# A change to a kernel

A Trainium2 kernel in Tile for eight cores. Each change is traced through the code before it is run; then its result is given, and at the end why.

## The inputs

From the reference program:

~~~python
kernel_name = 'mk_seq_preln_d1_jaxref_r8_adc419'
~~~

The reference program's inputs, by name, type and shape, before any split over the cores:

~~~text
L0_attn_x: bfloat16 [32, 256, 128]
L0_attn_W_in: bfloat16 [128, 512]
L0_attn_W_delta: bfloat16 [256, 256]
L0_attn_b_delta: bfloat16 [256]
L0_attn_W_B: bfloat16 [256, 16]
L0_attn_W_C: bfloat16 [256, 16]
L0_attn_A_log: bfloat16 [256, 16]
L0_attn_D_param: bfloat16 [256]
L0_attn_W_out: bfloat16 [256, 128]
L0_ffn_Wg: bfloat16 [8, 128]
L0_ffn_routing_bias: bfloat16 [8]
L0_ffn_W1: bfloat16 [8, 341, 128]
L0_ffn_W2: bfloat16 [8, 341, 128]
L0_ffn_W3: bfloat16 [8, 128, 341]
L0_ffn_Ws1: bfloat16 [341, 128]
L0_ffn_Ws2: bfloat16 [341, 128]
L0_ffn_Ws3: bfloat16 [128, 341]
~~~

## The kernel

This version passes the check below.

~~~python
from contextlib import ExitStack
from concourse import mybir
import concourse.bass as bass
from concourse.masks import make_identity
A = mybir.AluOpType
F = mybir.ActivationFunctionType
BF = mybir.dt.bfloat16
F32 = mybir.dt.float32
FR = mybir.dt.float32r
T = 256
W = 512
N = 16
H = 341
E = 8
HN = (128, 128, 85)
AXES = ("core_a", "core_b", "hbm")
def input_shard_spec():
    s = (AXES, None, None)
    return {"L0_attn_x": s, "L0_ffn_W1": s, "L0_ffn_W2": s, "L0_ffn_W3": s}
def kernel(tc, ins, outs):
    nc = tc.nc
    V, S, P, G, Q = nc.vector, nc.scalar, nc.tensor, nc.gpsimd, nc.sync
    out = outs[0][:, :, :]
    ins = {k: v[tuple(slice(None) for _ in v.shape)] for k, v in ins.items()}
    x = ins["L0_attn_x"]
    with ExitStack() as st:
        en = st.enter_context
        cst = en(tc.sbuf_pool(name="const", bufs=1))
        w1 = en(tc.sbuf_pool(name="w1", bufs=1))
        w2 = en(tc.sbuf_pool(name="w2", bufs=2))
        w3 = en(tc.sbuf_pool(name="w3", bufs=3))
        w4 = en(tc.sbuf_pool(name="w4", bufs=4))
        w6 = en(tc.sbuf_pool(name="w6", bufs=6))
        dr = en(tc.tile_pool(name="dr", bufs=1, space=bass.MemoryType.DRAM))
        pd = en(tc.psum_pool(name="pd", bufs=3))
        py = en(tc.psum_pool(name="py", bufs=1))
        ph = en(tc.psum_pool(name="ph", bufs=2))
        po = en(tc.psum_pool(name="po", bufs=1))
        en(tc.manual_schedule(engines={mybir.EngineType.Activation, mybir.EngineType.PE, mybir.EngineType.DVE, mybir.EngineType.Pool}))
        wall = cst.tile([128, 8, 9 * 128], BF, name="wall")
        every = [dr.tile([8, 128, 256], BF, name=f"every{b}") for b in range(4)]
        cc = en(tc.collective(replica_groups=[list(range(8))], shared_outs=[wall[:]] + [t[:, :, :] for t in every], sems=5))
        x_sb = cst.tile([128, 4, 2, 128], BF, name="x_sb")
        winb = cst.tile([128, 512], BF, name="winb")
        alog = cst.tile([128, 2, N], BF, name="alog")
        wdel = cst.tile([128, 2, 256], FR, name="wdel")
        wb = cst.tile([128, 2, N], FR, name="wb")
        wc = cst.tile([128, 2, N], FR, name="wc")
        bdf = cst.tile([128, 2], F32, name="bdf")
        dpf = cst.tile([128, 2], F32, name="dpf")
        wout = cst.tile([128, 2, 128], BF, name="wout")
        wg = cst.tile([8, 128], BF, name="wg")
        rb = cst.tile([128, E], BF, name="rb")
        xv = x.rearrange("b (p c) d -> p b c d", c=2)
        Q.dma_start(out=x_sb[:, 0:2], in_=xv[:, 0:2])
        S.dma_start(out=winb[:], in_=ins["L0_attn_W_in"])
        Q.dma_start(out=alog[:], in_=ins["L0_attn_A_log"].rearrange("(k p) n -> p k n", p=128))
        Q.dma_start(out=x_sb[:, 2:4], in_=xv[:, 2:4])
        ident = cst.tile([128, 128], BF, name="ident")
        make_identity(nc, ident[:])
        G.dma_start(out=wdel[:], in_=ins["L0_attn_W_delta"].rearrange("(k p) n -> p k n", p=128))
        G.dma_start(out=wb[:], in_=ins["L0_attn_W_B"].rearrange("(k p) n -> p k n", p=128))
        def late_loads():
            with nc.allow_non_contiguous_dma(reason="small"):
                G.dma_start(out=bdf[:], in_=ins["L0_attn_b_delta"].rearrange("(k p) -> p k", p=128))
                G.dma_start(out=wc[:], in_=ins["L0_attn_W_C"].rearrange("(k p) n -> p k n", p=128))
                G.dma_start(out=dpf[:], in_=ins["L0_attn_D_param"].rearrange("(k p) -> p k", p=128))
        raws = []
        for sfx in ("W", "Ws"):
            r1 = cst.tile([128, 3, 128], BF, name="r1" + sfx)
            r2 = cst.tile([128, 3, 128], BF, name="r2" + sfx)
            r3 = cst.tile([128, H], BF, name="r3" + sfx)
            g1, g2, g3 = [ins[f"L0_ffn_W{i}"][0] if sfx == "W" else ins[f"L0_ffn_Ws{i}"] for i in (1, 2, 3)]
            for r, g in ((r1, g1), (r2, g2)):
                Q.dma_start(out=r[:, 0:2, :], in_=g[0:256, :].rearrange("(j p) d -> p j d", p=128))
                Q.dma_start(out=r[0:85, 2, :], in_=g[256:341, :])
            Q.dma_start(out=r3[:], in_=g3)
            raws.append((r1, r2, r3))
        Q.dma_start(out=wout[:], in_=ins["L0_attn_W_out"].rearrange("(k p) n -> p k n", p=128))
        Q.dma_start(out=wg[:], in_=ins["L0_ffn_Wg"])
        Q.dma_start(out=rb[:], in_=ins["L0_ffn_routing_bias"].unsqueeze(0).broadcast_to([128, E]))
        warm = ph.tile([128, 512], F32, tag="h", name="hb")
        for _ in range(44):
            P.matmul(warm[:, 0:128], lhsT=ident[:], rhs=ident[:], start=True, stop=True)
        mhalf = cst.tile([128, 8], F32, name="mhalf")
        V.memset(mhalf[:], -0.5)
        identR = cst.tile([128, 128], FR, name="identR")
        V.tensor_copy(identR[:], ident[:])
        win = cst.tile([128, 512], FR, name="win")
        V.tensor_scalar(win[:], winb[:], 0.5, None, A.mult)
        af = cst.tile([128, 2, N], F32, name="af")
        S.activation(af[:], alog[:], F.Exp)
        V.tensor_scalar(af[:], af[:], -1.0, None, A.mult)
        ND = 6
        dAs = [cst.tile([128, 2, 2, T], F32, name=f"dA{i}") for i in range(ND)]
        for t in dAs:
            V.memset(t[:, :, :, 0:1], 0.0)
        def layernorm(xin, dst, tg):
            sts = w2.tile([128, 4, 6], F32, tag="st" + tg, name="sts")
            mv = w2.tile([128, 4, 2], F32, tag="mv" + tg, name="mv")
            for c in range(4):
                V.bn_stats(sts[:, c, :], xin[:, c, :])
            for c in range(4):
                V.bn_aggr(mv[:, c, :], sts[:, c, :])
            rs = w2.tile([128, 4], F32, tag="rs" + tg, name="rs")
            G.tensor_scalar(rs[:], mv[:, :, 1], 1e-5, None, A.add)
            G.tensor_tensor(rs[:], rs[:], mhalf[:, 0:4], A.pow)
            yield
            yield
            for c in range(4):
                V.tensor_scalar(dst[:, c, :], xin[:, c, :], mv[:, c, 0:1], rs[:, c:c + 1], A.subtract, A.mult)
        uT = [cst.tile([128, 2, W], FR, name=f"uT{p}") for p in range(2)]
        rT = [cst.tile([128, 2, W], BF, name=f"rT{p}") for p in range(2)]
        xnT = [cst.tile([128, W], FR, name=f"xnT{p}") for p in range(2)]
        def hbank(dt=F32, n=512):
            return ph.tile([128, n], dt, tag="h", name="hb")
        def norm1(p):
            xn = w1.tile([128, 4, 128], FR, name="xn")
            yield from layernorm(x_sb[:, 2 * p:2 * p + 2].rearrange("p b c d -> p (b c) d"), xn, "a")
            pt = hbank(FR)
            for c in range(4):
                P.transpose(pt[:, c * 128:(c + 1) * 128], xn[:, c, :], identR[:])
            yield
            dst, src = xnT[p][:].rearrange("d (b p c) -> d b c p", b=2, c=2), pt[:].rearrange("d (b c p) -> d b c p", b=2, c=2)
            V.tensor_copy(dst, src)
            yield
        def inproj(p, col, k):
            pu = hbank()
            P.matmul(pu[:], lhsT=win[:, col + k * 128:col + (k + 1) * 128], rhs=xnT[p][:], start=True, stop=True)
            return pu
        def gated_tanh(p, dst, col):
            for k in range(2):
                pu = inproj(p, col, k)
                th = w2.tile([128, W], F32, name="th")
                S.activation(th[:], pu[:], F.Tanh)
                yield
                V.scalar_tensor_tensor(dst[p][:, k, :], th[:], 1.0, pu[:], A.add, A.mult)
                yield
        dl = [None, None]
        duT = [None, None]
        btok = [None, None]
        du = [None, None]
        cdr = dr.tile([2, N, W], F32, name="cdr")
        def delta_m(p, m):
            if m == 0:
                dl[p] = w1.tile([128, 2, W], F32, tag=f"dl{p}", name="dl")
            pdl = hbank()
            for k in range(2):
                P.matmul(pdl[:], lhsT=wdel[:, k, m * 128:(m + 1) * 128], rhs=uT[p][:, k, :], start=k == 0, stop=k == 1)
            S.activation(dl[p][:, m, :], pdl[:], F.Softplus, bias=bdf[:, m:m + 1])
        def du_mul(p, m):
            if m == 0:
                du[p] = w1.tile([128, 2, W], FR, name="du")
                duT[p] = w1.tile([128, 4, 256], FR, tag=f"duT{p}", name="duT")
            V.tensor_tensor(du[p][:, m, :], dl[p][:, m, :], uT[p][:, m, :], A.mult)
        def du_tr(p, m):
            pt = hbank(FR)
            for c in range(4):
                P.transpose(pt[:, c * 128:(c + 1) * 128], du[p][:, m, c * 128:(c + 1) * 128], identR[:])
            return pt
        def du_evac(p, m, pt, on_act):
            dst, src = duT[p][:, :, m * 128:(m + 1) * 128], pt[:].rearrange("p (c d) -> p c d", c=4)
            if on_act:
                S.activation(dst, src, F.Copy)
            else:
                V.tensor_copy(dst, src)
        def delta_fin(p):
            for m in range(2):
                du_mul(p, m)
                yield
                pt = du_tr(p, m)
                yield
                du_evac(p, m, pt, True)
                yield
        def bproj(p):
            btok[p] = w1.tile([128, 4, N], F32, tag=f"btok{p}", name="btok")
            pbc = hbank()
            for c in range(4):
                for k in range(2):
                    P.matmul(pbc[:, c * N:(c + 1) * N], lhsT=uT[p][:, k, c * 128:(c + 1) * 128], rhs=wb[:, k, :], start=k == 0, stop=k == 1)
            yield
            if p == 0:
                V.tensor_copy(btok[p][:], pbc[:, 0:4 * N].rearrange("p (c n) -> p c n", c=4))
            else:
                S.activation(btok[p][:], pbc[:, 0:4 * N].rearrange("p (c n) -> p c n", c=4), F.Copy)
            yield
        def cproj(p):
            pcc = hbank()
            for k in range(2):
                P.matmul(pcc[0:N, :], lhsT=wc[:, k, :], rhs=uT[p][:, k, :], start=k == 0, stop=k == 1)
            yield
            ctmp = w1.tile([N, W], F32, name="ctmp")
            S.activation(ctmp[:], pcc[0:N, :], F.Copy)
            Q.dma_start(out=cdr[p], in_=ctmp[:])
            yield
        Ds = {}
        Cs = {}
        def diag(D, p, q, c0, c1, n0, n1):
            cs, ns = c1 - c0, n1 - n0
            G.affine_select(out=D[:, c0:c1, n0:n1, :], in_=btok[p][:, c0:c1, q * 4 + n0:q * 4 + n1].unsqueeze(3).broadcast_to([128, cs, ns, 128]),
                            compare_op=A.is_equal, fill=0.0, base=0, pattern=[[0, cs], [0, ns], [-1, 128]], channel_multiplier=1)
        def makeD(p, q):
            D = w2.tile([128, 4, 4, 128], FR, name="D")
            for n in range(4):
                Ds[p, q * 4 + n] = D
            if p * 4 + q == 0:
                for n in (0, 2):
                    for c in (0, 2):
                        diag(D, p, q, c, c + 2, n, n + 2)
                        yield
            elif p * 4 + q < 7:
                diag(D, p, q, 0, 3, 0, 4)
                yield
                for n in range(4):
                    S.activation(D[:, 3, n, :], ident[:], F.Copy, scale=btok[p][:, 3, q * 4 + n:q * 4 + n + 1])
                    if n % 2:
                        yield
            else:
                diag(D, p, q, 0, 2, 0, 4)
                yield
                diag(D, p, q, 2, 4, 0, 4)
                yield
        def loadC(p, i):
            C = w6.tile([128, 2, W], F32, name="C")
            Q.dma_start(out=C[:], in_=cdr[p, i * 2:(i + 1) * 2].unsqueeze(0).broadcast_to([128, 2, W]))
            Cs[p, i] = C
        def directC(p, i):
            C = w6.tile([128, 2, W], F32, name="C")
            for n in range(2):
                pc = hbank()
                for k in range(2):
                    P.matmul(pc[:], lhsT=wc[:, k, 2 * i + n:2 * i + n + 1].broadcast_to([128, 128]), rhs=uT[p][:, k, :], start=k == 0, stop=k == 1)
                S.activation(C[:, n, :], pc[:], F.Copy)
            Cs[p, i] = C
        x1 = [cst.tile([128, 4, 128], F32, name=f"x1{p}") for p in range(2)]
        xn2T = [cst.tile([128, W], BF, name=f"xn2T{p}") for p in range(2)]
        xws = [None, None]
        dAt = {}
        ecnt = [0]
        def exps(k):
            p, np_, m = k // 16, k % 16 // 2, k % 2
            dA = dAs[k % ND]
            for s_ in range(2):
                n = 2 * np_ + s_
                S.activation(dA[:, :, s_, 1:T], dl[p][:, m, :].rearrange("p (b t) -> p b t", b=2)[:, :, 1:T], F.Exp, scale=af[:, m, n:n + 1])
            dAt[k] = dA
        pbs = {}
        def idx(i):
            return i // 4, i // 2 % 2, i % 2
        def dbu(p, i):
            np_, m, b = idx(i)
            n = 2 * np_
            pb = pd.tile([128, W], F32, name="pb", tag="pb")
            for c in range(2):
                cc_ = 2 * b + c
                P.matmul(pb[:].rearrange("p (s t) -> p s t", s=2)[:, :, c * 128:(c + 1) * 128], lhsT=duT[p][:, cc_, m * 128:(m + 1) * 128],
                         rhs=Ds[p, n][:, cc_, n % 4:n % 4 + 2, :], start=True, stop=True)
            pbs[p, i] = pb
        yps = {}
        prs = {}
        DMUL = (3, 18, 30)
        def scan(p, i):
            np_, m, b = idx(i)
            hs = w4.tile([128, W], F32, name="hs")
            pr = w6.tile([128, W], FR, name="pr")
            V.tensor_tensor_scan(hs[:], dAt[p * 16 + i // 2][:, b].rearrange("p s t -> p (s t)"), pbs[p, i][:], 0.0, A.mult, A.add)
            (V if p * 32 + i in DMUL else G).tensor_tensor(pr[:].rearrange("p (s t) -> p s t", s=2), hs[:].rearrange("p (s t) -> p s t", s=2), Cs[p, np_][:, :, b * T:(b + 1) * T], A.mult)
            prs[p, i] = pr
        def ysum(p, i):
            np_, m, b = idx(i)
            if np_ == 0 and b == 0:
                yps[p, m] = py.tile([128, W], F32, tag=f"y{m}", name="yp")
                P.matmul(yps[p, m][:], lhsT=diagd[:, m, :], rhs=uT[p][:, m, :], start=True, stop=False, skip_group_check=True)
            for s_ in range(2):
                P.matmul(yps[p, m][:, b * T:(b + 1) * T], lhsT=identR[:], rhs=prs[p, i][:, s_ * T:(s_ + 1) * T], start=False,
                         stop=np_ == N // 2 - 1 and s_ == 1, skip_group_check=True)
        def bank(p, dt=F32, n=512):
            return py.tile([128, n], dt, name="yp", tag="y1") if p else hbank(dt, n)
        def post(p):
            yg = w1.tile([128, 2, W], BF, name="yg")
            for m in range(2):
                V.tensor_tensor(yg[:, m, :], yps[p, m][:], rT[p][:, m, :], A.mult)
                yield
            pa = bank(p)
            for b in range(2):
                for c in range(2):
                    for m in range(2):
                        P.matmul(pa[:, (2 * b + c) * 128:(2 * b + c + 1) * 128], lhsT=yg[:, m, b * T:(b + 1) * T].rearrange("d (p c) -> d c p", c=2)[:, c, :], rhs=wout[:, m, :], start=m == 0, stop=m == 1)
            yield
            V.tensor_tensor(x1[p][:], pa[:].rearrange("p (c d) -> p c d", c=4), x_sb[:, 2 * p:2 * p + 2].rearrange("p b c d -> p (b c) d"), A.add)
            xn2 = w1.tile([128, 4, 128], BF, name="xn2")
            yield from layernorm(x1[p], xn2, "b")
            yield
            pt = bank(p, BF, 1024)
            for c in range(4):
                P.transpose(pt[:, c * 128:(c + 1) * 128], xn2[:, c, :], ident[:])
            yield
            S.activation(xn2T[p][:], pt[:, 0:W], F.Copy)
            yield
        wts = [None, None]
        def router(p):
            pg = bank(p)
            for c in range(4):
                P.matmul(pg[:, c * E:(c + 1) * E], lhsT=xn2T[p][:, c * 128:(c + 1) * 128], rhs=wgT[:], start=True, stop=True)
            yield
            gate = w2.tile([128, 4, E], F32, name="gate")
            V.tensor_tensor(gate[:], pg[:, 0:4 * E].rearrange("p (c e) -> p c e", c=4), rb[:].unsqueeze(1).broadcast_to([128, 4, E]), A.add)
            top = w2.tile([128, 4, 8], F32, name="top")
            mk = w2.tile([128, 4, E], F32, name="mk")
            ex = w2.tile([128, 4, E], F32, name="ex")
            sm = w2.tile([128, 4], F32, name="sm")
            wt = w2.tile([128, 4, E], BF, name="wt")
            for c in range(4):
                V.max(top[:, c, :], gate[:, c, :])
            V.tensor_tensor(ex[:], gate[:], top[:, :, 0:1].broadcast_to([128, 4, E]), A.subtract)
            if p == 0:
                S.activation(ex[:], ex[:], F.Exp)
            else:
                S.activation(ex[:], ex[:], F.Tanh, scale=0.5)
                dn = w2.tile([128, 4, E], F32, name="dn")
                V.tensor_scalar(dn[:], ex[:], -1.0, 1.0, A.mult, A.add)
                V.reciprocal(dn[:], dn[:])
                V.scalar_tensor_tensor(ex[:], ex[:], 1.0, dn[:], A.add, A.mult)
            V.tensor_tensor(mk[:], gate[:], top[:, :, 3:4].broadcast_to([128, 4, E]), A.is_ge)
            yield
            V.tensor_tensor(ex[:], ex[:], mk[:], A.mult)
            V.tensor_reduce(sm[:], ex[:], mybir.AxisListType.X, A.add)
            V.reciprocal(sm[:], sm[:])
            V.tensor_tensor(wt[:], ex[:], sm[:].unsqueeze(2).broadcast_to([128, 4, E]), A.mult)
            wts[p] = wt
            xws[p] = w1.tile([128, E, W], BF, tag="xw", name="xw")
            yield
        def xw_pe(p, e):
            pw = hbank()
            for c in range(4):
                P.matmul(pw[:, c * 128:(c + 1) * 128], lhsT=wts[p][:, c, e:e + 1].broadcast_to([128, 128]), rhs=ident[:], start=True, stop=True)
            return pw
        def xw_dve(p, e, pw):
            V.tensor_tensor(xws[p][:, e, :], pw[:], xn2T[p][:], A.mult)
        ops = [None, None]
        UN = [(e, j) for e in (8, 0, 1, 2, 3, 4, 5, 6, 7) for j in range(3)]
        h12 = {}
        gts = {}
        def wview(e):
            return (wall[:, e, :] if e < E else shT[:]).rearrange("p (k h) -> p k h", h=128)
        def f_h(p, u, alt=False):
            e, j = UN[u]
            M = HN[j]
            wv = wview(e)
            p1 = hbank()
            P.matmul(p1[0:M, :], lhsT=wv[:, j, 0:M], rhs=xn2T[p][:], start=True, stop=True)
            p2 = hbank()
            P.matmul(p2[0:M, :], lhsT=wv[:, 3 + j, 0:M], rhs=(xws[p][:, e, :] if e < E else xn2T[p][:]), start=True, stop=True)
            h12[p, u] = (p1, p2)
        sgs = {}
        def f_act(p, u):
            M = HN[UN[u][1]]
            sg = w6.tile([128, W], BF, name="sg")
            S.activation(sg[0:M, :], h12[p, u][0][0:M, :], F.Silu)
            h2 = w4.tile([128, W], BF, name="h2")
            S.activation(h2[0:M, :], h12[p, u][1][0:M, :], F.Copy)
            sgs[p, u] = (sg, h2)
        def f_mul(p, u):
            M = HN[UN[u][1]]
            gt = w4.tile([128, W], BF, name="gt")
            V.tensor_tensor(gt[0:M, :], sgs[p, u][0][0:M, :], sgs[p, u][1][0:M, :], A.mult)
            gts[p, u] = gt
        def f_out(p, u):
            e, j = UN[u]
            M = HN[j]
            if u == 0:
                ops[p] = po.tile([128, 512], F32, name="op")
            for c in range(4):
                P.matmul(ops[p][:, c * 128:(c + 1) * 128], lhsT=gts[p, u][0:M, c * 128:(c + 1) * 128], rhs=wview(e)[0:M, 6 + j, :],
                         start=u == 0 and c == 0, stop=u == len(UN) - 1 and c == 3, skip_group_check=True)
        def finish(p, b, op):
            bb = 2 * p + b
            y = w1.tile([128, 2, 128], BF, tag=f"yo{bb}", name="y")
            V.tensor_tensor(y[:], op.rearrange("p (c d) -> p c d", c=2), x1[p][:, 2 * b:2 * b + 2, :], A.add)
            inc = cc.remote_dma_broadcast_einops(every[bb][:, :, :], y[:].rearrange("p c d -> p (c d)"), remote_sem=cc.sems[1 + bb], repeat="R p f -> S R p f")
            cc.wait_inc(cc.sems[1 + bb], inc, acquire=[every[bb][:, :, :]])
            Q.dma_start(out=out.rearrange("(r b) (p c) d -> b r p (c d)", r=8, c=2)[bb], in_=every[bb][:, :, :])
        mine = cst.tile([128, 9 * 128], BF, name="mine")
        shT = cst.tile([128, 9 * 128], BF, name="shT")
        def prep(dst, rr):
            r1, r2, r3 = rr
            for i, r in enumerate((r1, r2)):
                pt = hbank(BF, 1024)
                for j in range(3):
                    P.transpose(pt[:, j * 128:j * 128 + HN[j]], r[0:HN[j], j, :], ident[0:HN[j], 0:HN[j]])
                yield
                S.activation(dst[:, i * 384:i * 384 + H], pt[:, 0:H], F.Copy)
                yield
            pt = hbank(BF, 1024)
            for j in range(3):
                P.transpose(pt[0:HN[j], j * 128:(j + 1) * 128], r3[:, j * 128:j * 128 + HN[j]], ident[:])
            yield
            S.activation(dst[:, 768:1024], pt[:, 0:256], F.Copy)
            S.activation(dst[0:85, 1024:1152], pt[0:85, 256:384], F.Copy)
            yield
        def send_weights():
            inc = cc.remote_dma_broadcast_einops(wall[:], mine[:], remote_sem=cc.sems[0], repeat="R p f -> S p R f")
            cc.wait_inc(cc.sems[0], inc, acquire=[wall[:]])
            yield
        def run(g):
            for _ in g:
                pass
        def chain(*gs):
            for g in gs:
                yield from g
        for t in (mine, shT):
            V.memset(t[64:128, 8 * 128:], 0.0)
            V.memset(t[:, 341:384], 0.0)
            V.memset(t[:, 384 + 341:768], 0.0)
        gen = norm1(0)
        gen1 = norm1(1)
        next(gen)
        late_loads()
        run(gen)
        next(gen1)
        run(gated_tanh(0, uT, 0))
        next(gen1)
        next(gen1)
        delta_m(0, 0)
        delta_m(0, 1)
        gb = bproj(0)
        next(gb)
        du_mul(0, 0)
        run(gb)
        gD = makeD(0, 0)
        run(gen1)
        du_mul(0, 1)
        pt0 = du_tr(0, 0)
        du_evac(0, 0, pt0, False)
        pt1 = du_tr(0, 1)
        run(gD)
        exps(0)
        du_evac(0, 1, pt1, True)
        dbu(0, 0)
        dbu(0, 1)
        exps(1)
        directC(0, 0)
        run(cproj(0))
        for i in range(1, 4):
            loadC(0, i)
        diagd = cst.tile([128, 2, 128], FR, name="diagd")
        wgT = cst.tile([128, E], BF, name="wgT")
        def diag_skip():
            for k in range(2):
                V.tensor_scalar(diagd[:, k, :], ident[:], dpf[:, k:k + 1], None, A.mult)
            yield
        def gateT():
            pt = hbank(BF, 1024)
            P.transpose(pt[:, 0:E], wg[:], ident[0:8, 0:8])
            yield
            S.activation(wgT[:], pt[:, 0:E], F.Copy)
            yield
        burst = [False]
        def phase1():
            burst[0] = True
            yield
            for p, dst, col in ((1, uT, 0), (0, rT, 256), (1, rT, 256)):
                for k in range(2):
                    pu = inproj(p, col, k)
                    S.activation(dst[p][:, k, :], pu[:], F.Silu, scale=2.0)
                yield
            delta_m(1, 0)
            delta_m(1, 1)
            burst[0] = False
            yield
        def idle(k):
            for _ in range(k):
                yield
        def loads(p, lst):
            for i in lst:
                loadC(p, i)
            yield
        def xw_all(p):
            prev = None
            for e in range(E):
                pw = xw_pe(p, e)
                wb_ = w2.tile([128, W], BF, name="wbc")
                S.activation(wb_[:], pw[:], F.Copy)
                if prev is not None:
                    xw_dve(p, *prev)
                prev = (e, wb_)
                yield
            xw_dve(p, *prev)
            yield
        t0 = chain(diag_skip(), idle(7), phase1(), bproj(1), cproj(1), delta_fin(1), loads(1, range(2)), prep(mine, raws[0]),
                   send_weights(), gateT(), prep(shT, raws[1]))
        t1 = chain(post(0), router(0), xw_all(0))
        fq = []
        fu = [0]
        F0 = 52
        def ffn_step(p, k, g=None):
            new = list(range(fu[0], min(fu[0] + k, len(UN))))
            fu[0] += len(new)
            for u in new:
                f_h(p, u)
                f_act(p, u)
            if g is not None:
                g()
            if len(fq) >= 2:
                for u in fq[-2]:
                    f_out(p, u)
            if fq:
                for u in fq[-1]:
                    f_mul(p, u)
            fq.append(new)
        YL = 3
        e = 2
        gDs = [makeD(q // 4, q % 4) for q in range(1, 8)]
        nxt = 4
        for g in range(64):
            if not burst[0] and e < min(32, g // 2 + ND):
                exps(e)
                e += 1
            if g % 2 == 0 and nxt < 16 and (nxt < 8 or g >= 22):
                if (nxt // 8, nxt % 8) not in Cs:
                    loadC(nxt // 8, nxt % 8)
                nxt += 1
            q = (g + 2) // 8
            if (g + 2) % 8 < 4 and 0 < (g + 2) // 8 + 1 and q < 7:
                next(gDs[q], None)
                if (g + 2) % 8 == 3:
                    run(gDs[q])
            if g == F0:
                run(t1)
            def mid(g=g):
                if g + 2 < 64:
                    dbu((g + 2) // 32, (g + 2) % 32)
                scan(g // 32, g % 32)
                if g >= YL:
                    ysum((g - YL) // 32, (g - YL) % 32)
            if g >= F0:
                ffn_step(0, 1, mid)
            else:
                mid()
            next(t0, None)
            if g >= 33:
                next(t1, None)
        for g in range(64 - YL, 64):
            ysum(1, g - 32)
        gp = chain(post(1), router(1))
        next(gp)
        next(gp)
        NU = len(UN)
        for u in fq[-2]:
            f_out(0, u)
        for u in fq[-1]:
            f_mul(0, u)
        tail = list(fq[-1])
        items = [(0, u) for u in range(fu[0], NU)] + [(1, u) for u in range(NU)]
        N0 = NU - fu[0]
        P1, SG, H2 = {}, {}, {}
        xq = []
        xdone = [-1]
        def xw_start():
            xdone[0] += 1
            e = xdone[0]
            pw = py.tile([128, W], F32, tag="y1", name="yp")
            for c in range(4):
                P.matmul(pw[:, c * 128:(c + 1) * 128], lhsT=wts[1][:, c, e:e + 1].broadcast_to([128, 128]), rhs=ident[:], start=True, stop=True)
            xq.append((e, pw))
        def last_p1(s_):
            p, u = items[s_]
            e, j = UN[u]
            M = HN[j]
            P1[s_] = hbank()
            P.matmul(P1[s_][0:M, :], lhsT=wview(e)[:, j, 0:M], rhs=xn2T[p][:], start=True, stop=True)
            SG[s_] = w6.tile([128, W], BF, name="sg")
            S.activation(SG[s_][0:M, :], P1[s_][0:M, :], F.Silu)
        def last_p2(s_):
            p, u = items[s_]
            e, j = UN[u]
            M = HN[j]
            p2 = pd.tile([128, W], F32, name="pb", tag="pb")
            P.matmul(p2[0:M, :], lhsT=wview(e)[:, 3 + j, 0:M], rhs=(xws[p][:, e, :] if e < E else xn2T[p][:]), start=True, stop=True)
            H2[s_] = p2
            if s_ % 2 or s_ < N0 - 2:
                h2 = w4.tile([128, W], BF, name="h2")
                S.activation(h2[0:M, :], p2[0:M, :], F.Copy)
                H2[s_] = h2
        def last_mul(s_):
            p, u = items[s_]
            M = HN[UN[u][1]]
            gt = w4.tile([128, W], BF, name="gt")
            V.tensor_tensor(gt[0:M, :], SG[s_][0:M, :], H2[s_][0:M, :], A.mult)
            gts[p, u] = gt
        def last_out(s_):
            p, u = items[s_]
            if p == 1 and u == 0:
                ops[1] = py.tile([128, W], F32, tag="y0", name="yp")
            e, j = UN[u]
            M = HN[j]
            for c in range(4):
                P.matmul(ops[p][:, c * 128:(c + 1) * 128], lhsT=gts[p, u][0:M, c * 128:(c + 1) * 128], rhs=wview(e)[0:M, 6 + j, :],
                         start=u == 0 and c == 0, stop=u == NU - 1 and c == 3, skip_group_check=True)
            if p == 0 and u == NU - 1:
                for b in range(2):
                    finish(0, b, ops[0][:, b * 256:(b + 1) * 256])
        n_ = len(items)
        last_p1(0)
        for s_ in range(n_ + 2):
            if next(gp, 1) == 1:
                if xq:
                    xw_dve(1, *xq.pop())
                if xdone[0] + 1 < E and s_ >= N0 + 3 * xdone[0]:
                    xw_start()
            if s_ + 1 < n_:
                if s_ + 1 >= N0:
                    run(gp)
                last_p1(s_ + 1)
            if s_ < n_:
                last_p2(s_)
            if 1 <= s_ <= n_:
                last_mul(s_ - 1)
            if s_ >= 2:
                if tail:
                    f_out(0, tail.pop())
                last_out(s_ - 2)
        for b in range(2):
            finish(1, b, ops[1][:, b * 256:(b + 1) * 256])
~~~

## The check

Each version is built for the chip and then run in the instruction-level simulator with its race detector on. The run must end, and the outputs must be finite and agree with the reference within bounds. A version can fail by a data race, a semaphore race, a deadlock, NaN or inf, wrong values, a read of memory that it has not written, or a refusal by the build. The simulator fills memory that was never written with NaN and refuses most reads of bytes that still belong to an earlier tile. Tile gives a tile its slot at its first write; tiles of one tag take their slots in the order in which the code first writes them, while other ready work may be reordered; a deadlock over slots is found when the kernel is built.

## Change 1, to the kernel above

~~~diff
--- before.py
+++ after.py
@@ -79,9 +79,11 @@
         Q.dma_start(out=wout[:], in_=ins["L0_attn_W_out"].rearrange("(k p) n -> p k n", p=128))
         Q.dma_start(out=wg[:], in_=ins["L0_ffn_Wg"])
         Q.dma_start(out=rb[:], in_=ins["L0_ffn_routing_bias"].unsqueeze(0).broadcast_to([128, E]))
-        warm = ph.tile([128, 512], F32, tag="h", name="hb")
-        for _ in range(44):
-            P.matmul(warm[:, 0:128], lhsT=ident[:], rhs=ident[:], start=True, stop=True)
+        warm = pd.tile([128, W], F32, name="pb", tag="pb")
+        def keep(n):
+            for _ in range(n):
+                P.matmul(warm[:, 0:128], lhsT=ident[:], rhs=ident[:], start=True, stop=True)
+        keep(58)
         mhalf = cst.tile([128, 8], F32, name="mhalf")
         V.memset(mhalf[:], -0.5)
         identR = cst.tile([128, 128], FR, name="identR")
@@ -91,7 +93,7 @@
         af = cst.tile([128, 2, N], F32, name="af")
         S.activation(af[:], alog[:], F.Exp)
         V.tensor_scalar(af[:], af[:], -1.0, None, A.mult)
-        ND = 6
+        ND = 8
         dAs = [cst.tile([128, 2, 2, T], F32, name=f"dA{i}") for i in range(ND)]
         for t in dAs:
             V.memset(t[:, :, :, 0:1], 0.0)
@@ -117,6 +119,8 @@
         def norm1(p):
             xn = w1.tile([128, 4, 128], FR, name="xn")
             yield from layernorm(x_sb[:, 2 * p:2 * p + 2].rearrange("p b c d -> p (b c) d"), xn, "a")
+            if p:
+                yield
             pt = hbank(FR)
             for c in range(4):
                 P.transpose(pt[:, c * 128:(c + 1) * 128], xn[:, c, :], identR[:])
@@ -131,7 +135,7 @@
         def gated_tanh(p, dst, col):
             for k in range(2):
                 pu = inproj(p, col, k)
-                th = w2.tile([128, W], F32, name="th")
+                th = w4.tile([128, W], F32, name="hs", tag="hs")
                 S.activation(th[:], pu[:], F.Tanh)
                 yield
                 V.scalar_tensor_tensor(dst[p][:, k, :], th[:], 1.0, pu[:], A.add, A.mult)
@@ -261,7 +265,7 @@
         DMUL = (3, 18, 30)
         def scan(p, i):
             np_, m, b = idx(i)
-            hs = w4.tile([128, W], F32, name="hs")
+            hs = w4.tile([128, W], F32, name="hs", tag="hs")
             pr = w6.tile([128, W], FR, name="pr")
             V.tensor_tensor_scan(hs[:], dAt[p * 16 + i // 2][:, b].rearrange("p s t -> p (s t)"), pbs[p, i][:], 0.0, A.mult, A.add)
             (V if p * 32 + i in DMUL else G).tensor_tensor(pr[:].rearrange("p (s t) -> p s t", s=2), hs[:].rearrange("p (s t) -> p s t", s=2), Cs[p, np_][:, :, b * T:(b + 1) * T], A.mult)
@@ -417,8 +421,13 @@
         next(gen)
         late_loads()
         run(gen)
+        keep(14)
         next(gen1)
-        run(gated_tanh(0, uT, 0))
+        gt_ = gated_tanh(0, uT, 0)
+        next(gt_)
+        next(gt_)
+        run(gt_)
+        keep(18)
         next(gen1)
         next(gen1)
         delta_m(0, 0)
@@ -428,7 +437,6 @@
         du_mul(0, 0)
         run(gb)
         gD = makeD(0, 0)
-        run(gen1)
         du_mul(0, 1)
         pt0 = du_tr(0, 0)
         du_evac(0, 0, pt0, False)
@@ -441,6 +449,7 @@
         exps(1)
         directC(0, 0)
         run(cproj(0))
+        run(gen1)
         for i in range(1, 4):
             loadC(0, i)
         diagd = cst.tile([128, 2, 128], FR, name="diagd")
@@ -487,12 +496,12 @@
                 yield
             xw_dve(p, *prev)
             yield
-        t0 = chain(diag_skip(), idle(7), phase1(), bproj(1), cproj(1), delta_fin(1), loads(1, range(2)), prep(mine, raws[0]),
+        t0 = chain(diag_skip(), idle(6), phase1(), bproj(1), cproj(1), delta_fin(1), loads(1, range(2)), prep(mine, raws[0]),
                    send_weights(), gateT(), prep(shT, raws[1]))
         t1 = chain(post(0), router(0), xw_all(0))
         fq = []
         fu = [0]
-        F0 = 52
+        F0 = 48
         def ffn_step(p, k, g=None):
             new = list(range(fu[0], min(fu[0] + k, len(UN))))
             fu[0] += len(new)
@@ -525,8 +534,6 @@
                 next(gDs[q], None)
                 if (g + 2) % 8 == 3:
                     run(gDs[q])
-            if g == F0:
-                run(t1)
             def mid(g=g):
                 if g + 2 < 64:
                     dbu((g + 2) // 32, (g + 2) % 32)
~~~

### Trace

1. The diff by hunk.
 - `warm` moves from `ph` tag "h" to `pd` tag "pb"; `keep(n)` wraps its matmuls, first with 58.
 - `ND` goes 6 → 8, adding two 4096-byte `dAs`.
 - `norm1(1)` gains a yield before its transposes.
 - `th` moves from `w2` to `w4` tag "hs"; the scan's `hs` gets that tag explicitly.
 - `keep(14)` and `keep(18)` are added, and `gated_tanh` is stepped by hand.
 - `run(gen1)` moves to after `run(cproj(0))`.
 - `idle(7)` becomes `idle(6)`, and `F0` 52 → 48.
 - `if g == F0: run(t1)` is removed.

2. `warm`: could its bank be taken by `dbu` while `keep` still writes it? PSUM holds pd 3 + py 2 + ph 2 + po 1 = 8 banks, unchanged. `warm` is the first "pb" tile. Its last writer is `keep(18)`, which precedes `dbu(0, 0)` on TensorE. `dbu(0,0)` and `dbu(0,1)` take the other two slots, and the third "pb" tile waits for a release whose accessors are all earlier. Each `keep` matmul has `start=True` and nobody reads the result. Operands are bf16 `ident`, written by `make_identity`. This leaves no wait cycle.

3. SBUF bytes per partition, since growth is 8192 − 4096 (two `th` slots gone).
 - const: wall 18432, x_sb 2048, winb 1024, alog 64, wdel 2048, wb and wc 256, bdf and dpf 16, wout 512, wg 256, rb 16, ident 256, raws 4436, mhalf 32, identR 512, win 2048, af 128, dAs 32768, uT 8192, rT 4096, xnT 4096, x1 4096, xn2T 2048, diagd 1024, wgT 16, mine and shT 4608. Sum 93028.
 - w1: xn 2048, dl 8192, du 4096, duT 8192, btok 512, ctmp 2048, yg 2048, xn2 1024, xw 8192, yo 2048. Sum 38400.
 - w2: D 16384, wbc 2048, norm scraps 576, router scraps 1440. Sum 20448.
 - w4: hs 8192, h2 4096, gt 4096 = 16384. w6: C 24576, pr 12288, sg 6144 = 43008.
 - Total 211268. Rounding small tiles up to 32 bytes adds about 220. The Trainium skill's SBUF page gives 224 − 16 = 208 KiB, or 212992. It fits by about 1.5 KiB; whether helpers take SBUF of their own is not printed.

4. `dAs` ring with 8 buffers. `exps(k)` runs only while `k < g//2 + 8`, so the reused buffer belonged to k−8 ≤ g//2 − 1, whose scans are i ≤ g−1, already issued. Column 0 of all eight is zeroed by the `for t in dAs` memset, and exps write `1:T`. First trips: g=0..5 issue k=2..7, g=6,7 issue 8 and 9, g=8..11 are held by `burst`, g=12..17 issue 10..15, and g=18 issues 16. The burst needs only k=4,5.

5. Does `exps(16)` at g=18 find `dl[1]`? `t0` advances once per g: `diag_skip` at g=0, idle at g=1..6, `phase1` opening at g=7, its three stages at 8, 9, 10, and `delta_m(1, *)` at g=11. Written before read.

6. Startup order. `gen1` is advanced once before `gated_tanh` and twice after; the new yield makes the third advance stop after xn is normalised. `run(gen1)` then transposes and copies into `xnT[1]`. Its first reader is `inproj(1, ...)` at g=8. xn's single slot was released by `norm1(0)`'s transposes long before. Tag "h" is now less loaded: each delta, B, du, directC and C bank is evacuated before two later ones are needed. The later VectorE copy waits for transposes behind `directC` and `cproj`, which do not depend on later VectorE work.

7. "hs" tag: two `th` tiles are first written, then scan tiles, with equal shapes and dtype. `th` is released by the `scalar_tensor_tensor`, which precedes every scan.

8. The removed `run(t1)` drained t1 before the feed-forward. Are values now late? t1 has 8 (post) + 3 (router) + 9 (xw_all) = 20 yields. Advances from g=33 through g=47 make 15, past `xn2T[0]` and into expert 3. Units at g=48..50 have e=8 and need only `xn2T[0]` and `shT`. Expert 0 is read at g=51; `xw_dve(0,0)` is issued on advance 13, g=45. Expert 1 is read at g=54, and advance 20 at g=52 finishes expert 7. All are written first.

9. `shT` and `wall`: t0 has 38 yields (1+6+5+2+2+6+1+6+1+2+6), so `prep(shT, ...)` finishes at g=37 and `send_weights` is issued at g=29, before the first wall read at g=51. `wgT` is ready at g=31, and the router starts at g=41. Interleaved `xw_pe` and `f_h` share two "h" slots, each emptied by an immediate ACT copy; wbc and sg wait on VectorE work from previous steps.

10. C tiles: main issues `loadC(1,0)` at g=22, and t0 then loads (1,0) again and (1,1) in the same g. The third takes the slot of (0,4), whose scans ended at g=19. The duplicate has equal contents.

11. The tail. Units 0..15 run in the loop, so N0 = 11. gp has 11 yields, two taken early; it ends at s_=9, where `s_ >= N0 - 3` allows `xw_start`. At s_=10 `xw_dve(1, 0)` first writes xws[1], whose only slot still has the reader `last_p2(10)` of xws[0], written later in the code. Does that lock? TensorE before `last_p2(10)` has `last_p1(11)` and `last_out(7)`, needing `last_mul(7)` from s_=8. The "pb" slot wanted is that of `last_p2(7)`, freed by an ACT copy (7 < 9) whose h2 slot needs `last_mul(3)`. `last_p1(11)`'s sg needs `last_mul(5)`. All are VectorE work ahead of `xw_dve`, so TensorE passes and VectorE resumes.

12. After that, expert e≥1 starts at 11+3(e−1) and is multiplied one step later (expert 1 at 12), while its first reader is at 14+3e (expert 1 at 17). `ops[1]` takes "y0" at s_=13, after `yps[1,0]` was read. `tail` is [15], consumed at s_=2.

13. Weighing: the riskiest access is the early `xw_dve(1, 0)` into the single xw slot, closed by `if s_ % 2 or s_ < N0 - 2`, which frees banks through ACT, and by the earlier `last_mul` lines. The thin SBUF margin is the remaining doubt. No fault was found, so a pass is expected.

Verdict before the run: it passes the check (chance of passing: 82 in 100).

### Result

The version passed the check.

## Why change 1 passed

A near version was refused by the build:

~~~text
ValueError: Not enough space for pool "w6" with 42 kb per partition, max_allocated=0 in MemoryType.SB. There was 39.3125 kb per partition left
Pool allocated at kernel.py:39
~~~

From that version to this one:

~~~diff
--- before.py
+++ after.py
@@ -136,5 +136,5 @@
             for k in range(2):
                 pu = inproj(p, col, k)
-                th = w2.tile([128, W], F32, name="th")
+                th = w4.tile([128, W], F32, name="hs", tag="hs")
                 S.activation(th[:], pu[:], F.Tanh)
                 yield
@@ -266,5 +266,5 @@
         def scan(p, i):
             np_, m, b = idx(i)
-            hs = w4.tile([128, W], F32, name="hs")
+            hs = w4.tile([128, W], F32, name="hs", tag="hs")
             pr = w6.tile([128, W], FR, name="pr")
             V.tensor_tensor_scan(hs[:], dAt[p * 16 + i // 2][:, b].rearrange("p s t -> p (s t)"), pbs[p, i][:], 0.0, A.mult, A.add)
~~~

The likeliest break was SBUF space. `ND = 8` adds two `dA` tiles of 2 × 2 × 256 × 4 = 4096 bytes, 8192 in all.

The line that keeps the build legal is `th = w4.tile([128, W], F32, name="hs", tag="hs")`. The near version still had `th` in `w2`, whose two slots of 2048 bytes come to 4096. Its message says "w6" wanted 42 kb, 43008 bytes (C 24576, pr 12288, sg 6144), with 39.3125 kb, 40256 bytes, left. It was 2752 short. Giving back 4096 leaves 44352, so "w6" fits with 1344 bytes spare. The message fixes this result; the 208 KiB limit behind it agrees with the skill's SBUF page.

Sharing the tag costs nothing, because tiles of one tag share that pool's slots and both shapes are [128, 512] F32. `gated_tanh` is called once, so only two `th` tiles exist. Each is last read by the `scalar_tensor_tensor` that makes `uT[0]`, ahead of every scan. The second differing line only spells out the tag that the scan's `hs` must share.

Elsewhere, `e < min(32, g // 2 + ND)` lets a `dA` buffer be rewritten only after both of its scans are issued, and dropping `run(t1)` is safe since expert 0 is multiplied at g=45 and read at g=51.

On a chip. No chip run of this version is shown, and a pass in the simulator leaves that open.

The trace in hindsight. The forecast was right. Step 3 decided it: its byte lists add up to 211268, and it credits the two `th` slots. Two details are off. Step 3, "It fits by about 1.5 KiB": the near version's message gives 40256 + 4096 − 43008 = 1344 bytes, 1.3125 KiB. Step 2, "the third "pb" tile waits for a release": `warm`, `dbu(0, 0)` and `dbu(0, 1)` fill the three slots, so the fourth tile, that of `dbu(0, 2)`, is the first to wait. Neither changes the finding. Step 3 left open whether helpers take SBUF of their own; the pass shows that whatever they take still fits. The pass also agrees with step 11's account of the early `xw_dve(1, 0)`.

To carry over. When a change deepens a ring of SBUF tiles, add up every pool in bytes with its slot counts. When another tile is moved onto an existing tag to pay for it, check that its shape fits the slot and that its last read comes before the tag's later users need the slots.
